# A change to a kernel

A Trainium2 kernel in Tile for eight cores. Each change is traced through the code before it is run; then its result is given, and at the end why.

## The inputs

From the reference program:

~~~python
kernel_name = 'mk_macaron_d1_jaxref_r4_77d11f'
_drawn_inputs = setup_float32
def setup_float32(seed: int=0):
    np.random.seed(seed)
    _w = jnp.asarray
    def _L0_attn_setup():
        import jax, jax.numpy as jnp
        import numpy as np
        D_MODEL = 512
        N_HEAD = 16
        HEAD_DIM = D_MODEL // N_HEAD
        SCALE = 1.0 / HEAD_DIM ** 0.5
        key = jax.random.key(0)
        kx, kq, kk, kv, ko = jax.random.split(key, 5)
        std = 1.0 / np.sqrt(D_MODEL)
        return {'x': jax.random.normal(kx, (2, 512, D_MODEL), dtype=jnp.float32), 'w_q': jax.random.normal(kq, (D_MODEL, D_MODEL), dtype=jnp.float32) * std, 'w_k': jax.random.normal(kk, (D_MODEL, D_MODEL), dtype=jnp.float32) * std, 'w_v': jax.random.normal(kv, (D_MODEL, D_MODEL), dtype=jnp.float32) * std, 'w_o': jax.random.normal(ko, (D_MODEL, D_MODEL), dtype=jnp.float32) * std}
    _L0_attn_in = _L0_attn_setup()
    def _L0_ffn_setup():
        import jax, jax.numpy as jnp
        import numpy as np
        @jax.custom_vjp
        def ste_sign(x):
            return jnp.sign(x)
        def _ste_fwd(x):
            return (jnp.sign(x), None)
        def _ste_bwd(_, g):
            return (g,)
        ste_sign.defvjp(_ste_fwd, _ste_bwd)
        D_MODEL = 512
        D_HIDDEN = 2048
        key = jax.random.key(0)
        k_x, k_up, k_dn = jax.random.split(key, 3)
        x = jax.random.normal(k_x, (2, 512, D_MODEL), dtype=jnp.float32)
        up_weight = jax.random.normal(k_up, (D_HIDDEN, D_MODEL), dtype=jnp.float32) * 0.02
        down_weight = jax.random.normal(k_dn, (D_MODEL, D_HIDDEN), dtype=jnp.float32) * 0.02
        up_scale = jnp.ones((D_HIDDEN,), dtype=jnp.float32)
        down_scale = jnp.ones((D_MODEL,), dtype=jnp.float32)
        output_scale = jnp.ones((1,), dtype=jnp.float32)
        return {'x': x, 'up_weight': up_weight, 'down_weight': down_weight, 'up_scale': up_scale, 'down_scale': down_scale, 'output_scale': output_scale}
    _L0_ffn_in = _L0_ffn_setup()
    _d = {'L0_attn_x': _L0_attn_in['x'], 'L0_attn_w_q': _L0_attn_in['w_q'], 'L0_attn_w_k': _L0_attn_in['w_k'], 'L0_attn_w_v': _L0_attn_in['w_v'], 'L0_attn_w_o': _L0_attn_in['w_o'], 'L0_ffn_up_weight': _L0_ffn_in['up_weight'], 'L0_ffn_down_weight': _L0_ffn_in['down_weight'], 'L0_ffn_up_scale': _L0_ffn_in['up_scale'], 'L0_ffn_down_scale': _L0_ffn_in['down_scale'], 'L0_ffn_output_scale': _L0_ffn_in['output_scale']}
    _x0 = _d['L0_attn_x']
    _d['L0_attn_x'] = jax.random.normal(jax.random.fold_in(jax.random.key(0), 1), (2, 2048, 512), dtype=_x0.dtype)
    del _x0
    return _d
def setup_float32(seed=0):
    import zlib
    import numpy as np
    out = dict(_drawn_inputs(seed))
    spreads = {'L0_ffn_up_scale': (1.0, 0.2), 'L0_ffn_down_scale': (1.0, 0.2)}
    factors = {'L0_attn_w_q': 8.0, 'L0_attn_w_k': 8.0, 'L0_attn_w_v': 8.0, 'L0_attn_w_o': 8.0}
    for name, (base, spread) in spreads.items():
        noise = np.random.default_rng([zlib.crc32(name.encode()), seed]).standard_normal(out[name].shape)
        drawn = base * np.exp(spread * noise) if base else spread * noise
        out[name] = jnp.asarray(drawn.astype(out[name].dtype))
    for name, factor in factors.items():
        out[name] = (out[name] * factor).astype(out[name].dtype)
    return out
def setup_inputs():
    return {k: jnp.asarray(v).astype(jnp.bfloat16) for k, v in setup_float32(0).items()}
~~~

## The kernel

This version passes the check below.

~~~python
import numpy as np
from concourse import mybir
import concourse.bass as bass
from concourse.masks import make_identity
BF = mybir.dt.bfloat16
F32 = mybir.dt.float32
ALU = mybir.AluOpType
ACTF = mybir.ActivationFunctionType
AX = mybir.AxisListType
RG = [list(range(8))]
EPS = 1e-5
ONE2 = float(np.array([0x3F803F80], dtype=np.uint32).view(np.float32)[0])
def input_shard_spec():
    a = ("core_a", "core_b", "hbm")
    return {
        "L0_attn_x": (None, a, None),
        "L0_ffn_up_weight": (a, None),
        "L0_ffn_up_scale": (a,),
        "L0_ffn_down_weight": (None, a),
        "L0_attn_w_q": (a, None),
        "L0_attn_w_k": (a, None),
        "L0_attn_w_v": (a, None),
        "L0_attn_w_o": (None, a),
    }
def kernel(tc, ins, outs):
    nc = tc.nc
    out = outs[0]
    x_d = ins["L0_attn_x"]
    with (
        tc.sbuf_pool(name="const", bufs=1) as cst,
        tc.sbuf_pool(name="wnat", bufs=1) as wnat,
        tc.sbuf_pool(name="act", bufs=2) as act,
        tc.sbuf_pool(name="work", bufs=3) as wk,
        tc.sbuf_pool(name="big", bufs=1) as big,
        tc.psum_pool(name="pu", bufs=3) as pu,
        tc.psum_pool(name="ppv", bufs=1) as ppv,
        tc.psum_pool(name="pm", bufs=1) as pm,
    ):
        nc.scalar.preload_act_table_set("natural_log_exp_and_others")
        xt = [cst.tile([128, 2, 512], BF, name=f"xt{b}") for b in range(2)]
        usc_n = wnat.tile([32, 128], BF, name="usc_n")
        os_sb = cst.tile([128, 1], BF, name="os_sb")
        wu = wnat.tile([128, 2, 512], BF, name="wu")
        wd = wnat.tile([128, 4, 256], BF, name="wd")
        wqk = wnat.tile([128, 512], BF, name="wqk")
        wv = wnat.tile([64, 512], BF, name="wv")
        wo = wnat.tile([128, 4, 64], BF, name="wo")
        nc.sync.dma_start(out=wu[:], in_=ins["L0_ffn_up_weight"].rearrange("(a p) d -> p a d", p=128))
        nc.scalar.dma_start(out=usc_n[0:2, :], in_=ins["L0_ffn_up_scale"].rearrange("(a p) -> a p", p=128))
        nc.scalar.dma_start(out=usc_n[2:6, :], in_=ins["L0_ffn_down_scale"].rearrange("(a p) -> a p", p=128))
        nc.scalar.dma_start(out=os_sb[:], in_=ins["L0_ffn_output_scale"][:].unsqueeze(0).to_broadcast([128, 1]))
        nc.sync.dma_start(out=xt[0][:], in_=x_d[0].rearrange("(t p) d -> p t d", p=128))
        nc.sync.dma_start(out=wd[:], in_=ins["L0_ffn_down_weight"].rearrange("(a p) h -> p a h", p=128))
        nc.sync.dma_start(out=wqk[0:64], in_=ins["L0_attn_w_q"][:, :])
        nc.sync.dma_start(out=wqk[64:128], in_=ins["L0_attn_w_k"][:, :])
        nc.sync.dma_start(out=wv[:], in_=ins["L0_attn_w_v"][:, :])
        nc.sync.dma_start(out=wo[:], in_=ins["L0_attn_w_o"].rearrange("(a p) e -> p a e", p=128))
        nc.sync.dma_start(out=xt[1][:], in_=x_d[1].rearrange("(t p) d -> p t d", p=128))
        ident = cst.tile([128, 128], BF, name="ident")
        make_identity(nc, ident[:])
        eps = cst.tile([128, 1], F32, name="eps")
        nc.vector.memset(eps[:], EPS)
        ones = cst.tile([128, 32], BF, name="ones")
        nc.vector.memset(ones[:], 1.0)
        qks = cst.tile([128, 1], F32, name="qks")
        nc.vector.memset(qks[0:64], 32.0 ** -0.5)
        nc.vector.memset(qks[64:128], 1.0)
        Gq = [cst.tile([128, 4, 8, 64], BF, name=f"Gq{b}") for b in range(2)]
        Gk = [cst.tile([128, 2048], BF, name=f"Gk{b}") for b in range(2)]
        Vt = [cst.tile([128, 16, 64], BF, name=f"Vt{b}") for b in range(2)]
        for b in range(2):
            for r in (32, 96):
                nc.gpsimd.memset(Gk[b][r:r + 32].bitcast(F32), ONE2)
                nc.gpsimd.memset(Gq[b][r:r + 32].rearrange("p g s t -> p (g s t)").bitcast(F32), 0.0)
        mneg = [cst.tile([128, 4, 128], BF, name=f"mneg{i}") for i in range(2)]
        for m in mneg:
            nc.gpsimd.memset(m[:], 0.0)
        uT = cst.tile([128, 2, 8, 512], BF, name="uT")
        dT = cst.tile([128, 8, 2, 512], BF, name="dT")
        wT = cst.tile([128, 8, 4, 192], BF, name="wT")
        woT = cst.tile([128, 4, 512], BF, name="woT")
        def unit(dtype=F32):
            return pu.tile([128, 1024], F32, name="u") if dtype == F32 else pu.tile([128, 2048], BF, name="u")
        def misc(dtype=F32):
            return pm.tile([128, 512], F32, name="m") if dtype == F32 else pm.tile([128, 1024], BF, name="m")
        sc_ps = misc(BF)
        nc.tensor.transpose(sc_ps[:, 0:6], usc_n[0:6, :], ident[0:6, 0:6])
        scl = cst.tile([128, 6], F32, name="scl")
        nc.vector.tensor_copy(scl[:], sc_ps[:, 0:6])
        osf = cst.tile([128, 1], F32, name="osf")
        nc.vector.tensor_copy(osf[:], os_sb[:])
        nc.vector.tensor_scalar(scl[:, 2:6], scl[:, 2:6], osf[:], 0.5, op0=ALU.mult, op1=ALU.mult)
        def ln_stats(xin):
            st = wk.tile([128, 6], F32, name="st")
            mv = wk.tile([128, 4], F32, name="mv")
            nc.vector.bn_stats(st[:], xin)
            nc.vector.bn_aggr(mv[:, 0:2], st[:])
            nc.scalar.activation(mv[:, 2:3], mv[:, 1:2], ACTF.Ln, bias=eps[:])
            nc.scalar.activation(mv[:, 3:4], mv[:, 2:3], ACTF.Exp, scale=-0.5)
            xn = wk.tile([128, 512], BF, name="xn")
            nc.vector.tensor_scalar(xn[:], xin, mv[:, 0:1], mv[:, 3:4], op0=ALU.subtract, op1=ALU.mult)
            return xn
        def ln_tr(xn, xnT_out, ps):
            for dc in range(4):
                nc.tensor.transpose(ps[:, dc * 128:(dc + 1) * 128], xn[:, dc * 128:(dc + 1) * 128], ident[:])
            nc.scalar.copy(xnT_out, ps[:, 0:512].rearrange("p (c t) -> p c t", c=4))
        def gather(dst, src, pattern, sizes=None):
            with tc.collective(replica_groups=RG, shared_outs=[dst], sems=1) as cc:
                inc = cc.remote_dma_broadcast_einops(dst, src, remote_sem=cc.sems[0], repeat=pattern, sizes=sizes)
                cc.wait_inc(cc.sems[0], inc, acquire=[dst])
        uTs = wnat.tile([128, 2, 512], BF, name="uTs")
        dTs = wnat.tile([128, 2, 512], BF, name="dTs")
        wTs = wnat.tile([128, 4, 192], BF, name="wTs")
        woTs = wnat.tile([64, 512], BF, name="woTs")
        def prep_up():
            nc.scalar.activation(wu[:], wu[:], ACTF.Sign)
            for a in range(2):
                nc.vector.tensor_scalar(wu[:, a, :], wu[:, a, :], scl[:, a:a + 1], None, op0=ALU.mult)
                ps = unit(BF)
                for dc in range(4):
                    nc.tensor.transpose(ps[:, dc * 128:(dc + 1) * 128], wu[:, a, dc * 128:(dc + 1) * 128], ident[:])
                nc.vector.tensor_copy(uTs[:, a, :], ps[:, 0:512])
                gather(uT[:, a], uTs[:, a], "R p f -> S p R f")
        def prep_dn():
            nc.scalar.activation(wd[:], wd[:], ACTF.Sign)
            for a in range(4):
                nc.vector.tensor_scalar(wd[:, a, :], wd[:, a, :], scl[:, 2 + a:3 + a], None, op0=ALU.mult)
            ps = unit(BF)
            for i in range(2):
                for a in range(4):
                    nc.tensor.transpose(ps[:, (i * 4 + a) * 128:(i * 4 + a + 1) * 128], wd[:, a, i * 128:(i + 1) * 128], ident[:])
            nc.vector.tensor_copy(dTs[:], ps[:, 0:1024].rearrange("p (i d) -> p i d", i=2))
            gather(dT[:].rearrange("p r i d -> p r (i d)"), dTs[:].rearrange("p i d -> p (i d)"), "R p f -> S p R f")
        def prep_qkv():
            ps = unit(BF)
            for dc in range(4):
                nc.tensor.transpose(ps[:, dc * 256:dc * 256 + 128], wqk[:, dc * 128:(dc + 1) * 128], ident[:])
                nc.tensor.transpose(ps[:, dc * 256 + 128:dc * 256 + 192], wv[:, dc * 128:(dc + 1) * 128], ident[0:64, 0:64])
            nc.vector.tensor_copy(wTs[:], ps[:, 0:1024].rearrange("p (c e) -> p c e", c=4)[:, :, 0:192])
            gather(wT[:].rearrange("p r c e -> p r (c e)"), wTs[:].rearrange("p c e -> p (c e)"), "R p f -> S p R f")
        def prep_wo():
            ps = unit(BF)
            for oc in range(4):
                nc.tensor.transpose(ps[0:64, oc * 128:(oc + 1) * 128], wo[:, oc, :], ident[:])
            nc.vector.tensor_copy(woTs[:], ps[0:64, 0:512])
            gather(woT[:], woTs[:], "R (j q) f -> S (R q) j f", sizes=dict(j=4))
        def ffn_up(xnT, n, hid, alloc, width):
            per = width // n
            for h0 in range(0, 16, per):
                ps = alloc()
                for i in range(per):
                    a, r = divmod(h0 + i, 8)
                    for dc in range(4):
                        nc.tensor.matmul(ps[:, i * n:(i + 1) * n], uT[:, a, r, dc * 128:(dc + 1) * 128],
                                         xnT[:, dc, :], start=dc == 0, stop=dc == 3)
                nc.scalar.activation(hid[:, h0:h0 + per, :], ps[:, 0:width].rearrange("p (k t) -> p k t", k=per), ACTF.Relu)
                yield width * 4 / 1.95
        def ffn_dn(hid, tsl, res_in, res_out, alloc):
            ps = alloc()
            for hc in range(16):
                a, r = divmod(hc, 8)
                nc.tensor.matmul(ps[:, 0:512], hid[:, hc, tsl], dT[:, r, a, :], start=hc == 0, stop=hc == 15)
                if hc % 4 == 3 and hc < 15:
                    yield 4 * 263
            nc.vector.tensor_tensor(res_out, ps[:, 0:512], res_in, op=ALU.add)
            yield 4 * 263
        x1 = [cst.tile([128, 2, 512], F32, name=f"x1_{b}") for b in range(2)]
        qk_sb = [cst.tile([128, 8, 256], BF, name=f"qk{b}") for b in range(2)]
        v_sb = [cst.tile([128, 2, 512], BF, name=f"v{b}") for b in range(2)]
        def prefix(b, alloc, width):
            xnT = act.tile([128, 4, 256], BF, name="xnT")
            xn = [ln_stats(xt[b][:, tt, :]) for tt in range(2)]
            for tt in range(2):
                ln_tr(xn[tt], xnT[:, :, tt * 128:(tt + 1) * 128], misc(BF))
                yield 264
            hid = big.tile([128, 16, 256], BF, name="hid")
            yield from ffn_up(xnT, 256, hid, alloc, width)
            xn = []
            for tt in range(2):
                yield from ffn_dn(hid, slice(tt * 128, tt * 128 + 128), xt[b][:, tt, :], x1[b][:, tt, :], alloc)
                xn.append(ln_stats(x1[b][:, tt, :]))
            for _ in range(3):
                yield 1000
            xnT2 = act.tile([128, 4, 256], BF, name="xnT")
            for tt in range(2):
                ln_tr(xn[tt], xnT2[:, :, tt * 128:(tt + 1) * 128], misc(BF))
                yield 264
            per = width // 256
            for s0 in range(0, 8, per):
                ps = alloc()
                for i in range(per):
                    for dc in range(4):
                        nc.tensor.matmul(ps[:, i * 256:(i + 1) * 256], wT[:, s0 + i, dc, 0:128], xnT2[:, dc, :],
                                         start=dc == 0, stop=dc == 3)
                nc.scalar.activation(qk_sb[b][:, s0:s0 + per, :],
                                     ps[:, 0:width].rearrange("p (k t) -> p k t", k=per), ACTF.Copy, scale=qks[:])
                yield width * 4 / 1.95
            for tt in range(2):
                ps = alloc()
                for dc in range(4):
                    nc.tensor.matmul(ps[:, 0:512], xnT2[:, dc, tt * 128:(tt + 1) * 128], wT[:, :, dc, 128:192],
                                     start=dc == 0, stop=dc == 3)
                nc.scalar.copy(v_sb[b][:, tt, :], ps[:, 0:512])
                yield 1052
            dsts = [Gq[b][0:32], Gq[b][64:96], Gk[b][0:32], Gk[b][64:96]]
            with tc.collective(replica_groups=RG, shared_outs=dsts + [Vt[b][:]], sems=1) as cc:
                inc = 0
                for n in range(4):
                    o = dsts[n] if n < 2 else dsts[n].rearrange("p (r t) -> p r t", r=8)
                    inc += cc.remote_dma_broadcast_einops(
                        o, qk_sb[b][32 * n:32 * n + 32], remote_sem=cc.sems[0],
                        rearrange="R p S (g t) -> S p g R t" if n < 2 else "R p S t -> S p R t",
                        sizes=dict(g=4) if n < 2 else None)
                inc += cc.remote_dma_broadcast_einops(Vt[b][:], v_sb[b][:], remote_sem=cc.sems[0],
                                                      rearrange="R p t (S e) -> S p (R t) e")
                cc.wait_inc(cc.sems[0], inc, acquire=dsts + [Vt[b][:]])
            yield 0
        mx_of = {}
        def s_unit(b, g, i, kc):
            if (b, g) not in mx_of:
                mx_of[(b, g)] = act.tile([128, 4, 2, 4], F32, name="mx")
            mx = mx_of[(b, g)]
            u = unit()
            for h in range(2):
                nc.tensor.matmul(u[:, h * 512:(h + 1) * 512], Gq[b][64 * h:64 * h + 64, g, 2 * i:2 * i + 2, :],
                                 Gk[b][64 * h:64 * h + 64, kc * 512:(kc + 1) * 512], start=True, stop=True)
            nc.vector.tensor_reduce(mx[:, i, :, kc], u[:].rearrange("p (h k) -> p h k", h=2), axis=AX.X, op=ALU.max)
        def s_fin(b, g):
            mx = mx_of[(b, g)]
            mn = mneg[g % 2]
            nc.vector.tensor_reduce(mn[:, :, 32::64], mx[:], axis=AX.X, op=ALU.max, negate=True)
            ps = misc()
            for i in range(4):
                nc.tensor.matmul(ps[:, i * 128:(i + 1) * 128], mn[:, i, :], ident[:], start=True, stop=True)
            for r in (32, 96):
                nc.scalar.copy(Gq[b][r:r + 32, g, :, :],
                               ps[r:r + 32, :].rearrange("p (s t) -> p s t", s=8))
        def e_unit(b, g, kt):
            u = unit()
            for h in range(2):
                nc.tensor.matmul(u[:, h * 512:(h + 1) * 512], Gk[b][64 * h:64 * h + 64, kt * 128:(kt + 1) * 128],
                                 Gq[b][64 * h:64 * h + 64, g, :, :], start=True, stop=True)
            p = wk.tile([128, 2, 512], BF, name="P", bufs=7)
            nc.scalar.activation(p[:], u[:].rearrange("p (h k) -> p h k", h=2), ACTF.Exp)
            return p
        def pv_unit(b, kt, p, acc):
            for h in range(2):
                nc.tensor.matmul(acc[32 * h:32 * h + 32, :], Vt[b][:, kt, 32 * h:32 * h + 32], p[:, h, :],
                                 start=kt == 0, stop=kt == 15)
            for h in range(2):
                nc.tensor.matmul(acc[64 + 32 * h:96 + 32 * h, :], ones[:], p[:, h, :], start=kt == 0, stop=kt == 15)
        aT = {}
        def norm_send(b, g, acc):
            rl = wk.tile([64, 512], F32, name="rl")
            ri = wk.tile([64, 512], F32, name="ri")
            nc.scalar.activation(rl[:], acc[64:128, :], ACTF.Ln)
            nc.scalar.activation(ri[:], rl[:], ACTF.Exp, scale=-1.0)
            at = wk.tile([64, 512], BF, name="at")
            nc.vector.tensor_tensor(at[:], acc[0:64, :], ri[:], op=ALU.mult)
            if g % 2 == 0:
                aT[(b, g // 2)] = cst.tile([128, 4, 128], BF, name=f"aT{b}{g // 2}")
            dst = aT[(b, g // 2)][:, :, g % 2 * 64:g % 2 * 64 + 64]
            with tc.collective(replica_groups=RG, shared_outs=[dst], sems=1) as cc:
                inc = cc.remote_dma_broadcast_einops(dst, at[:], remote_sem=cc.sems[0],
                                                     rearrange="R (j q) (S t) -> S (R q) j t", sizes=dict(j=4, S=8))
                cc.wait_inc(cc.sems[0], inc, acquire=[dst])
        def post(b, tt):
            for _ in range(3):
                yield 1000
            ps = misc()
            a = aT[(b, tt)]
            for j in range(4):
                nc.tensor.matmul(ps[:], a[:, j, :], woT[:, j, :], start=j == 0, stop=j == 3)
            x2 = act.tile([128, 512], F32, name="x2")
            nc.vector.tensor_tensor(x2[:], ps[:], x1[b][:, tt, :], op=ALU.add)
            xn = ln_stats(x2[:])
            yield 1052
            for _ in range(3):
                yield 1000
            xnT = act.tile([128, 4, 128], BF, name="xnT3")
            ln_tr(xn, xnT[:], misc(BF))
            yield 264
            hid = act.tile([128, 16, 128], BF, name="hid3")
            yield from ffn_up(xnT, 128, hid, misc, 512)
            o = act.tile([128, 512], BF, name="o")
            yield from ffn_dn(hid, slice(0, 128), x2[:], o[:], misc)
            ev = big.tile([128, 8, 512], BF, name="ev", bufs=2)
            gather(ev[:], o[:], "R p f -> S p R f")
            nc.sync.dma_start(out=out[b].rearrange("(r t p) d -> t p r d", r=8, t=2)[tt], in_=ev[:])
            yield 0
        prep_up()
        prep_dn()
        prep_qkv()
        for _ in prefix(0, unit, 1024):
            pass
        prep_wo()
        groups = [(b, g) for b in range(2) for g in range(4)]
        fillers = []
        p1 = prefix(1, misc, 512)
        fillers.append(p1)
        def fill(ns):
            while ns > 0 and fillers:
                try:
                    ns -= next(fillers[0])
                except StopIteration:
                    fillers.pop(0)
        with tc.manual_schedule(engines={mybir.EngineType.PE}):
            for k in range(16):
                s_unit(0, 0, k // 4, k % 4)
                if k >= 4:
                    fill(800)
            s_fin(0, 0)
            pend = []
            BLK = 2
            for n, (b, g) in enumerate(groups):
                acc = ppv.tile([128, 512], F32, name="acc")
                nxt = groups[n + 1] if n + 1 < len(groups) else None
                if nxt == (1, 0):
                    while p1 in fillers:
                        fill(1)
                prev = []
                for s in range(16):
                    if nxt is not None:
                        s_unit(nxt[0], nxt[1], s // 4, s % 4)
                    prev.append((s, e_unit(b, g, s)))
                    if s % BLK == BLK - 1:
                        while len(prev) > 1:
                            kt, p = prev.pop(0)
                            pv_unit(b, kt, p, acc)
                    if s % 2 == 1:
                        fill(1000)
                while prev:
                    kt, p = prev.pop(0)
                    pv_unit(b, kt, p, acc)
                if nxt is not None:
                    s_fin(*nxt)
                norm_send(b, g, acc)
                if g % 2 == 1:
                    fillers.append(post(b, g // 2))
            while fillers:
                fill(1)
~~~

## The check

Each version is built for the chip and then run in the instruction-level simulator with its race detector on. The run must end, and the outputs must be finite and agree with the reference within bounds. A version can fail by a data race, a semaphore race, a deadlock, NaN or inf, wrong values, a read of memory that it has not written, or a refusal by the build. The simulator fills memory that was never written with NaN and refuses most reads of bytes that still belong to an earlier tile. Tile gives a tile its slot at its first write; tiles of one tag take their slots in the order in which the code first writes them, while other ready work may be reordered; a deadlock over slots is found when the kernel is built.

## Change 1, to the kernel above

~~~diff
--- before.py
+++ after.py
@@ -1,3 +1,4 @@
+import itertools
 import numpy as np
 from concourse import mybir
 import concourse.bass as bass
@@ -32,11 +33,11 @@
         tc.sbuf_pool(name="act", bufs=2) as act,
         tc.sbuf_pool(name="work", bufs=3) as wk,
         tc.sbuf_pool(name="big", bufs=1) as big,
-        tc.psum_pool(name="pu", bufs=3) as pu,
+        tc.psum_pool(name="psa", bufs=3) as psa,
+        tc.psum_pool(name="pea", bufs=3) as pea,
         tc.psum_pool(name="ppv", bufs=1) as ppv,
         tc.psum_pool(name="pm", bufs=1) as pm,
     ):
-        nc.scalar.preload_act_table_set("natural_log_exp_and_others")
         xt = [cst.tile([128, 2, 512], BF, name=f"xt{b}") for b in range(2)]
         usc_n = wnat.tile([32, 128], BF, name="usc_n")
         os_sb = cst.tile([128, 1], BF, name="os_sb")
@@ -45,11 +46,14 @@
         wqk = wnat.tile([128, 512], BF, name="wqk")
         wv = wnat.tile([64, 512], BF, name="wv")
         wo = wnat.tile([128, 4, 64], BF, name="wo")
-        nc.sync.dma_start(out=wu[:], in_=ins["L0_ffn_up_weight"].rearrange("(a p) d -> p a d", p=128))
+        up_r = ins["L0_ffn_up_weight"].rearrange("(a p) d -> p a d", p=128)
+        nc.sync.dma_start(out=wu[:, 0, :], in_=up_r[:, 0, :])
         nc.scalar.dma_start(out=usc_n[0:2, :], in_=ins["L0_ffn_up_scale"].rearrange("(a p) -> a p", p=128))
+        nc.sync.dma_start(out=wu[:, 1, :], in_=up_r[:, 1, :])
         nc.scalar.dma_start(out=usc_n[2:6, :], in_=ins["L0_ffn_down_scale"].rearrange("(a p) -> a p", p=128))
-        nc.scalar.dma_start(out=os_sb[:], in_=ins["L0_ffn_output_scale"][:].unsqueeze(0).to_broadcast([128, 1]))
         nc.sync.dma_start(out=xt[0][:], in_=x_d[0].rearrange("(t p) d -> p t d", p=128))
+        nc.scalar.preload_act_table_set("natural_log_exp_and_others")
+        nc.sync.dma_start(out=os_sb[:], in_=ins["L0_ffn_output_scale"][:].unsqueeze(0).to_broadcast([128, 1]))
         nc.sync.dma_start(out=wd[:], in_=ins["L0_ffn_down_weight"].rearrange("(a p) h -> p a h", p=128))
         nc.sync.dma_start(out=wqk[0:64], in_=ins["L0_attn_w_q"][:, :])
         nc.sync.dma_start(out=wqk[64:128], in_=ins["L0_attn_w_k"][:, :])
@@ -68,21 +72,32 @@
         Gq = [cst.tile([128, 4, 8, 64], BF, name=f"Gq{b}") for b in range(2)]
         Gk = [cst.tile([128, 2048], BF, name=f"Gk{b}") for b in range(2)]
         Vt = [cst.tile([128, 16, 64], BF, name=f"Vt{b}") for b in range(2)]
-        for b in range(2):
+        mneg = [cst.tile([128, 4, 128], BF, name=f"mneg{i}") for i in range(2)]
+        warm = cst.tile([128, 512], BF, name="warm")
+        nc.vector.memset(warm[:].bitcast(F32), 0.0)
+        def aug_fill(b):
             for r in (32, 96):
+                nc.gpsimd.memset(Gq[b][r:r + 32].rearrange("p g s t -> p (g s t)").bitcast(F32), 0.0)
                 nc.gpsimd.memset(Gk[b][r:r + 32].bitcast(F32), ONE2)
-                nc.gpsimd.memset(Gq[b][r:r + 32].rearrange("p g s t -> p (g s t)").bitcast(F32), 0.0)
-        mneg = [cst.tile([128, 4, 128], BF, name=f"mneg{i}") for i in range(2)]
-        for m in mneg:
-            nc.gpsimd.memset(m[:], 0.0)
+        def warm_up(n):
+            for _ in range(n):
+                ps = misc()
+                nc.tensor.matmul(ps[:], warm[:, 0:128], warm[:], start=True, stop=True)
         uT = cst.tile([128, 2, 8, 512], BF, name="uT")
         dT = cst.tile([128, 8, 2, 512], BF, name="dT")
         wT = cst.tile([128, 8, 4, 192], BF, name="wT")
         woT = cst.tile([128, 4, 512], BF, name="woT")
-        def unit(dtype=F32):
-            return pu.tile([128, 1024], F32, name="u") if dtype == F32 else pu.tile([128, 2048], BF, name="u")
+        def sbank(dtype=F32):
+            return psa.tile([128, 512], F32, name="s") if dtype == F32 else psa.tile([128, 1024], BF, name="s")
+        def ebank(dtype=F32):
+            return pea.tile([128, 512], F32, name="e") if dtype == F32 else pea.tile([128, 1024], BF, name="e")
         def misc(dtype=F32):
             return pm.tile([128, 512], F32, name="m") if dtype == F32 else pm.tile([128, 1024], BF, name="m")
+        def cycle(*fs):
+            it = itertools.cycle(fs)
+            return lambda dtype=F32: next(it)(dtype)
+        unit = cycle(sbank, ebank)
+        warm_up(10)
         sc_ps = misc(BF)
         nc.tensor.transpose(sc_ps[:, 0:6], usc_n[0:6, :], ident[0:6, 0:6])
         scl = cst.tile([128, 6], F32, name="scl")
@@ -144,8 +159,9 @@
                 nc.tensor.transpose(ps[0:64, oc * 128:(oc + 1) * 128], wo[:, oc, :], ident[:])
             nc.vector.tensor_copy(woTs[:], ps[0:64, 0:512])
             gather(woT[:], woTs[:], "R (j q) f -> S (R q) j f", sizes=dict(j=4))
-        def ffn_up(xnT, n, hid, alloc, width):
-            per = width // n
+        def ffn_up(xnT, n, hid, alloc, both=False):
+            per = 512 // n
+            k = 0
             for h0 in range(0, 16, per):
                 ps = alloc()
                 for i in range(per):
@@ -153,55 +169,69 @@
                     for dc in range(4):
                         nc.tensor.matmul(ps[:, i * n:(i + 1) * n], uT[:, a, r, dc * 128:(dc + 1) * 128],
                                          xnT[:, dc, :], start=dc == 0, stop=dc == 3)
-                nc.scalar.activation(hid[:, h0:h0 + per, :], ps[:, 0:width].rearrange("p (k t) -> p k t", k=per), ACTF.Relu)
-                yield width * 4 / 1.95
-        def ffn_dn(hid, tsl, res_in, res_out, alloc):
+                    if (i + 1) * n == 256:
+                        yield 526
+                src = ps[:].rearrange("p (k t) -> p k t", k=per)
+                if both and k % 2:
+                    nc.vector.tensor_scalar_max(hid[:, h0:h0 + per, :], src, 0.0)
+                else:
+                    nc.scalar.activation(hid[:, h0:h0 + per, :], src, ACTF.Relu)
+                k += 1
+                yield 526
+        def ffn_dn(hid, tsl, res_in, res_out, alloc, cols=slice(0, 512)):
             ps = alloc()
+            n = cols.stop - cols.start
             for hc in range(16):
                 a, r = divmod(hc, 8)
-                nc.tensor.matmul(ps[:, 0:512], hid[:, hc, tsl], dT[:, r, a, :], start=hc == 0, stop=hc == 15)
-                if hc % 4 == 3 and hc < 15:
-                    yield 4 * 263
-            nc.vector.tensor_tensor(res_out, ps[:, 0:512], res_in, op=ALU.add)
-            yield 4 * 263
+                nc.tensor.matmul(ps[:, 0:n], hid[:, hc, tsl], dT[:, r, a, cols], start=hc == 0, stop=hc == 15)
+                if hc % 2 == 1 and hc < 15:
+                    yield n * 1.03
+            nc.vector.tensor_tensor(res_out, ps[:, 0:n], res_in, op=ALU.add)
+            yield n * 1.03
         x1 = [cst.tile([128, 2, 512], F32, name=f"x1_{b}") for b in range(2)]
         qk_sb = [cst.tile([128, 8, 256], BF, name=f"qk{b}") for b in range(2)]
         v_sb = [cst.tile([128, 2, 512], BF, name=f"v{b}") for b in range(2)]
-        def prefix(b, alloc, width):
+        def prefix(b, alloc, both=False):
             xnT = act.tile([128, 4, 256], BF, name="xnT")
             xn = [ln_stats(xt[b][:, tt, :]) for tt in range(2)]
             for tt in range(2):
-                ln_tr(xn[tt], xnT[:, :, tt * 128:(tt + 1) * 128], misc(BF))
+                ln_tr(xn[tt], xnT[:, :, tt * 128:(tt + 1) * 128], alloc(BF))
                 yield 264
-            hid = big.tile([128, 16, 256], BF, name="hid")
-            yield from ffn_up(xnT, 256, hid, alloc, width)
+            hid = big.tile([128, 16, 256], BF, name="hid", bufs=2)
+            yield from ffn_up(xnT, 256, hid, alloc, both)
             xn = []
             for tt in range(2):
                 yield from ffn_dn(hid, slice(tt * 128, tt * 128 + 128), xt[b][:, tt, :], x1[b][:, tt, :], alloc)
                 xn.append(ln_stats(x1[b][:, tt, :]))
-            for _ in range(3):
-                yield 1000
+            yield -3000
             xnT2 = act.tile([128, 4, 256], BF, name="xnT")
             for tt in range(2):
-                ln_tr(xn[tt], xnT2[:, :, tt * 128:(tt + 1) * 128], misc(BF))
+                ln_tr(xn[tt], xnT2[:, :, tt * 128:(tt + 1) * 128], alloc(BF))
                 yield 264
-            per = width // 256
-            for s0 in range(0, 8, per):
+            yield -800
+            for s0 in range(0, 8, 2):
                 ps = alloc()
-                for i in range(per):
+                for i in range(2):
                     for dc in range(4):
                         nc.tensor.matmul(ps[:, i * 256:(i + 1) * 256], wT[:, s0 + i, dc, 0:128], xnT2[:, dc, :],
                                          start=dc == 0, stop=dc == 3)
-                nc.scalar.activation(qk_sb[b][:, s0:s0 + per, :],
-                                     ps[:, 0:width].rearrange("p (k t) -> p k t", k=per), ACTF.Copy, scale=qks[:])
-                yield width * 4 / 1.95
+                    if i == 0:
+                        yield 526
+                src, dst = ps[:].rearrange("p (k t) -> p k t", k=2), qk_sb[b][:, s0:s0 + 2, :]
+                if both and s0 % 4:
+                    nc.vector.tensor_scalar(dst, src, qks[:], None, op0=ALU.mult)
+                else:
+                    nc.scalar.activation(dst, src, ACTF.Copy, scale=qks[:])
+                yield 526
             for tt in range(2):
                 ps = alloc()
                 for dc in range(4):
                     nc.tensor.matmul(ps[:, 0:512], xnT2[:, dc, tt * 128:(tt + 1) * 128], wT[:, :, dc, 128:192],
                                      start=dc == 0, stop=dc == 3)
+                    if dc == 1:
+                        yield 526
                 nc.scalar.copy(v_sb[b][:, tt, :], ps[:, 0:512])
-                yield 1052
+                yield 526
             dsts = [Gq[b][0:32], Gq[b][64:96], Gk[b][0:32], Gk[b][64:96]]
             with tc.collective(replica_groups=RG, shared_outs=dsts + [Vt[b][:]], sems=1) as cc:
                 inc = 0
@@ -220,11 +250,12 @@
             if (b, g) not in mx_of:
                 mx_of[(b, g)] = act.tile([128, 4, 2, 4], F32, name="mx")
             mx = mx_of[(b, g)]
-            u = unit()
-            for h in range(2):
-                nc.tensor.matmul(u[:, h * 512:(h + 1) * 512], Gq[b][64 * h:64 * h + 64, g, 2 * i:2 * i + 2, :],
+            u = [sbank(), sbank()]
+            for h in range(2):
+                nc.tensor.matmul(u[h][:], Gq[b][64 * h:64 * h + 64, g, 2 * i:2 * i + 2, :],
                                  Gk[b][64 * h:64 * h + 64, kc * 512:(kc + 1) * 512], start=True, stop=True)
-            nc.vector.tensor_reduce(mx[:, i, :, kc], u[:].rearrange("p (h k) -> p h k", h=2), axis=AX.X, op=ALU.max)
+            for h in range(2):
+                nc.vector.tensor_reduce(mx[:, i, h, kc:kc + 1], u[h][:], axis=AX.X, op=ALU.max)
         def s_fin(b, g):
             mx = mx_of[(b, g)]
             mn = mneg[g % 2]
@@ -236,12 +267,13 @@
                 nc.scalar.copy(Gq[b][r:r + 32, g, :, :],
                                ps[r:r + 32, :].rearrange("p (s t) -> p s t", s=8))
         def e_unit(b, g, kt):
-            u = unit()
-            for h in range(2):
-                nc.tensor.matmul(u[:, h * 512:(h + 1) * 512], Gk[b][64 * h:64 * h + 64, kt * 128:(kt + 1) * 128],
+            u = [ebank(), ebank()]
+            for h in range(2):
+                nc.tensor.matmul(u[h][:], Gk[b][64 * h:64 * h + 64, kt * 128:(kt + 1) * 128],
                                  Gq[b][64 * h:64 * h + 64, g, :, :], start=True, stop=True)
-            p = wk.tile([128, 2, 512], BF, name="P", bufs=7)
-            nc.scalar.activation(p[:], u[:].rearrange("p (h k) -> p h k", h=2), ACTF.Exp)
+            p = wk.tile([128, 2, 512], BF, name="P", bufs=8)
+            for h in range(2):
+                nc.scalar.activation(p[:, h, :], u[h][:], ACTF.Exp)
             return p
         def pv_unit(b, kt, p, acc):
             for h in range(2):
@@ -264,78 +296,128 @@
                 inc = cc.remote_dma_broadcast_einops(dst, at[:], remote_sem=cc.sems[0],
                                                      rearrange="R (j q) (S t) -> S (R q) j t", sizes=dict(j=4, S=8))
                 cc.wait_inc(cc.sems[0], inc, acquire=[dst])
-        def post(b, tt):
-            for _ in range(3):
-                yield 1000
-            ps = misc()
+        def post(b, tt, alloc, last=False):
+            yield -4000
+            ps = alloc()
             a = aT[(b, tt)]
             for j in range(4):
                 nc.tensor.matmul(ps[:], a[:, j, :], woT[:, j, :], start=j == 0, stop=j == 3)
+                if j == 1:
+                    yield 526
             x2 = act.tile([128, 512], F32, name="x2")
             nc.vector.tensor_tensor(x2[:], ps[:], x1[b][:, tt, :], op=ALU.add)
             xn = ln_stats(x2[:])
-            yield 1052
-            for _ in range(3):
-                yield 1000
+            yield 526
+            yield -3500
             xnT = act.tile([128, 4, 128], BF, name="xnT3")
-            ln_tr(xn, xnT[:], misc(BF))
+            ln_tr(xn, xnT[:], alloc(BF))
             yield 264
+            yield -600
             hid = act.tile([128, 16, 128], BF, name="hid3")
-            yield from ffn_up(xnT, 128, hid, misc, 512)
+            yield from ffn_up(xnT, 128, hid, alloc, last)
             o = act.tile([128, 512], BF, name="o")
-            yield from ffn_dn(hid, slice(0, 128), x2[:], o[:], misc)
-            ev = big.tile([128, 8, 512], BF, name="ev", bufs=2)
-            gather(ev[:], o[:], "R p f -> S p R f")
-            nc.sync.dma_start(out=out[b].rearrange("(r t p) d -> t p r d", r=8, t=2)[tt], in_=ev[:])
+            ov = out[b].rearrange("(r t p) d -> t p r d", r=8, t=2)[tt]
+            ev = big.tile([128, 8, 512], BF, name="ev", bufs=1)
+            if last:
+                for c in range(2):
+                    cs = slice(c * 256, c * 256 + 256)
+                    oc = act.tile([128, 256], BF, name=f"oc{c}", bufs=1)
+                    evc = big.tile([128, 8, 256], BF, name=f"evc{c}")
+                    yield from ffn_dn(hid, slice(0, 128), x2[:, cs], oc[:], alloc, cs)
+                    gather(evc[:], oc[:], "R p f -> S p R f")
+                    nc.sync.dma_start(out=ov[:, :, cs], in_=evc[:])
+            else:
+                yield from ffn_dn(hid, slice(0, 128), x2[:], o[:], alloc)
+                gather(ev[:], o[:], "R p f -> S p R f")
+                nc.sync.dma_start(out=ov, in_=ev[:])
             yield 0
-        prep_up()
-        prep_dn()
-        prep_qkv()
-        for _ in prefix(0, unit, 1024):
-            pass
-        prep_wo()
+        NS = 16
+        class Filler:
+            def __init__(self):
+                self.q, self.credit, self.wait = [], 0.0, 0.0
+            def run(self, ns, now=0):
+                self.credit += ns
+                self.wait -= now
+                while self.q and self.credit > 0 and self.wait <= 0:
+                    try:
+                        d = next(self.q[0])
+                    except StopIteration:
+                        self.q.pop(0)
+                        continue
+                    if d < 0:
+                        self.wait = -d
+                    else:
+                        self.credit -= d
+                self.credit = min(self.credit, 0.0) if not self.q or self.wait > 0 else self.credit
+            def drain(self, gen=None):
+                while self.q and (gen is None or gen in self.q):
+                    self.wait = 0
+                    self.run(1, 0)
+        fl = Filler()
         groups = [(b, g) for b in range(2) for g in range(4)]
-        fillers = []
-        p1 = prefix(1, misc, 512)
-        fillers.append(p1)
-        def fill(ns):
-            while ns > 0 and fillers:
-                try:
-                    ns -= next(fillers[0])
-                except StopIteration:
-                    fillers.pop(0)
+        sseq = [(b, g, k) for b, g in groups for k in range(16)]
+        LEAD = 2
+        def s_step(t):
+            if t < len(sseq):
+                b, g, k = sseq[t]
+                s_unit(b, g, k // 4, k % 4)
+                if k == 15:
+                    return b, g
+            return None
         with tc.manual_schedule(engines={mybir.EngineType.PE}):
-            for k in range(16):
-                s_unit(0, 0, k // 4, k % 4)
-                if k >= 4:
-                    fill(800)
-            s_fin(0, 0)
-            pend = []
-            BLK = 2
-            for n, (b, g) in enumerate(groups):
-                acc = ppv.tile([128, 512], F32, name="acc")
-                nxt = groups[n + 1] if n + 1 < len(groups) else None
-                if nxt == (1, 0):
-                    while p1 in fillers:
-                        fill(1)
-                prev = []
-                for s in range(16):
-                    if nxt is not None:
-                        s_unit(nxt[0], nxt[1], s // 4, s % 4)
-                    prev.append((s, e_unit(b, g, s)))
-                    if s % BLK == BLK - 1:
-                        while len(prev) > 1:
-                            kt, p = prev.pop(0)
-                            pv_unit(b, kt, p, acc)
-                    if s % 2 == 1:
-                        fill(1000)
-                while prev:
-                    kt, p = prev.pop(0)
-                    pv_unit(b, kt, p, acc)
-                if nxt is not None:
-                    s_fin(*nxt)
-                norm_send(b, g, acc)
-                if g % 2 == 1:
-                    fillers.append(post(b, g // 2))
-            while fillers:
-                fill(1)
+            prep_up()
+            warm_up(6)
+            prep_dn()
+            prep_qkv()
+            prep_wo()
+            aug_fill(0)
+            for m in mneg:
+                nc.gpsimd.memset(m[:].rearrange("p a b -> p (a b)").bitcast(F32), 0.0)
+            aug_fill(1)
+            p1 = prefix(1, cycle(misc, ebank))
+            fl.q.append(p1)
+            for d in prefix(0, unit, True):
+                if d < 0:
+                    fl.run(-d, 1e9)
+            fl.run(3000, 1e9)
+            fins = []
+            for t in range(16 + LEAD):
+                f = s_step(t)
+                fl.run(850, 1150)
+                if f:
+                    s_fin(*f)
+            ets = [(n, s) for n in range(8) for s in range(16)]
+            pend, accs = [], {}
+            fin = []
+            def pv_pop(keep):
+                while len(pend) > keep:
+                    n, s, p = pend.pop(0)
+                    b, g = groups[n]
+                    if s == 0:
+                        accs[n] = ppv.tile([128, 512], F32, name="acc")
+                    pv_unit(b, s, p, accs[n])
+                    if s == 15:
+                        norm_send(b, g, accs[n])
+                        if g % 2 == 1:
+                            last = (b, g) == (1, 3)
+                            fl.q.append(post(b, g // 2, tail if b == 1 else misc, last))
+            tail = cycle(misc, sbank)
+            for t, (n, s) in enumerate(ets):
+                st = t + 16 + LEAD
+                if st < len(sseq) and sseq[st] == (1, 0, 0):
+                    fl.drain(p1)
+                f = s_step(st)
+                pend.append((n, s, e_unit(*groups[n], s)))
+                if f:
+                    fin.append(f)
+                if s % 2 == 0:
+                    if s >= 4:
+                        pv_pop(1)
+                    elif s == 2:
+                        pv_pop(3)
+                else:
+                    while fin:
+                        s_fin(*fin.pop(0))
+                    fl.run(700, 2800)
+            pv_pop(0)
+            fl.drain()
~~~

### Trace

1. Hunks in order.
 - Pools: `pu` (3 × two banks) becomes `psa` (3) and `pea` (3), one bank per tile; `ppv` and `pm` stay at one each.
 - Loads: `wu` is split in two; `os_sb` and the table preload move.
 - `aug_fill`, `warm`, `warm_up`, `sbank`, `ebank`, `cycle` are new.
 - `ffn_up` and the qk/v loops now yield inside an open tile, and `ffn_dn` does so more often.
 - `prefix` takes `alloc` for everything; `hid` has two slots.
 - `s_unit`/`e_unit` use two single banks; `P` has 8 slots.
 - `post` takes `alloc`, with a split tail for `last`.
 - `Filler` with credit and wait replaces `fill`; the prep work moves inside `manual_schedule` on PE.

2. PSUM space: 3+3+1+1 = 8 banks, the full 8 of the core. It fits.

3. SBUF space per partition: `cst` about 99.3 KiB including `warm`, `wnat` 13.3, `act` about 21.5 with `oc0/oc1`, `wk` about 34.5 with `P` at 16, `big` 32 (`hid` 16, `ev` 8, `evc0/1` 8). That is about 201 of roughly 208 KiB, so it fits.

4. New operands. `tensor_scalar_max` and `tensor_scalar` read one PSUM tensor and write bf16 SBUF, which VectorE may do. `mx[:, i, h, kc:kc + 1]` is a [128,1] output of a free-axis max, legal. `warm` is set before the warm matmuls. `aug_fill(0)` and `aug_fill(1)` precede `prefix(0)`'s collective and every `s_unit` in code order, so the rows 32/96 are written before they are read.

5. Slots of `xn` (three). At `prefix(0)`'s `yield -3000`, its two second-norm `xn` are live while p1 writes two more. The fourth needs a slot, and PE runs p1's first `ln_tr` ahead of p1's second, so the third tile's slot frees in time. Slots come from a free pool, so this does not cycle. The same holds for one filler `ebank` held beside the two of an `e_unit`: three slots suffice.

6. The single `pm` slot. `s_fin` does `ps = misc()` and writes it on PE. A filler may also hold a `misc` tile across a yield: `ffn_dn` yields at `if hc % 2 == 1 and hc < 15`. Can `s_fin` come between? The older code had the same shape, so its counts matter: its 12 calls of `fill(800)` ran one (264+264+1050), seven up tiles and exactly four `ffn_dn` yields, closing the tile before `s_fin(0, 0)`; group 0's eight calls ran four `ffn_dn` yields, three pauses and the transposes with one up tile, closed again; later groups end likewise between tiles. Its safety rests on that count, so the new count has to be run.

7. p1 uses `cycle(misc, ebank)`. In `prefix(0)`, run(3000): 264, 264, five 526 yields, credit -158. run(800): two yields, -410. run(3000): five, -40; 12 of 16 up yields done, none open. First loop at 850 per step: t=0,1 finish up; t=2 to 6 the first `ffn_dn` (8 yields of 527.36), credit -412.88; t=7 to 11 the second, -381.76; t=12 meets -3000, credit 0; t=13,14 wait; t=15 does both transposes and meets -800. `s_fin(0, 0)` follows with `misc` closed. t=16, 17 do two qk tiles, credit -404.

8. Main loop, run(700, 2800) at odd s. `st = t + 18`, so k==15 falls at t = 13, 29, 45, 61, ..., all s=13, and `s_fin` runs before that step's `fl.run`. t=1: third qk tile open (-230); t=3 closed; t=5 fourth; t=7 v open on `misc`; t=9 closed; t=11 second v closed (-412). At t=13 `misc` is free, `s_fin` is fine, and p1 ends. So at t=46 `fl.drain(p1)` does nothing.

9. `post(0, 0)`: at t=30 `pv_pop(1)` leaves one entry; at t=34 (s=2) `pend` holds t=30..34 and `pv_pop(3)` pops 30 and 31, the latter s=15 of group (0,1). `tail if b == 1 else misc` gives plain `misc`. Runs:
 - t=35: -4000, credit 0. t=37: wait 1200. t=39: wait -1600, two yields, -352; tile closed.
 - t=41: 348, meets -3500, credit 0. t=43: wait 700. t=45: `s_fin` with `misc` free; then the run does 264 and meets -600, credit 0.
 - t=47: up tile 0 closed, -352. t=49: tile 1 open, -178. t=51: closed, -4. t=53: tile 2 closed, -356. t=55: tile 3 open, -182. t=57: closed, -8.
 - t=59: credit 692; `ffn_dn` takes its `misc` tile; yields after hc=1 (164.64) and hc=3 (-362.72). It stops with 4 of 16 matmuls issued.

10. At t=61, st=79 is `(1, 0, 15)`. `while fin: s_fin(*fin.pop(0))` runs before `fl.run(700, 2800)`. Its first matmul writes a new tile of tag `m` in the one-slot `pm`. The slot is held by `ffn_dn`'s tile, released only after `nc.vector.tensor_tensor(res_out, ps[:, 0:n], ...)`, which needs the matmuls hc=4..15. Those come later in code, and `manual_schedule` for PE keeps code order. PE cannot pass `s_fin`'s matmul, and that matmul waits for PE's own later work: a cycle.

11. Could reordering elsewhere free the slot? The accumulation's remaining matmuls are all on PE, so no freedom of the other engines helps. Both tiles bear name `m`, so no other slot serves. The credit arithmetic is plain Python at trace time, so the state is the same on every schedule.

12. Remaining places: the `last` tail uses `oc0/oc1` and `evc0/evc1` with separate collectives and disjoint columns of `x2` and `out`, ordered by the tile dependencies. `ev` with one slot waits for its previous store. Neither comes before step 10.

13. Weighing: the one finding is the slot cycle on `pm` at t=61, certain by count and detectable at build time before any value is computed. Nothing earlier was found to refuse the build or race. The forecast is a deadlock.

Verdict before the run: it deadlocks (chance of passing: 6 in 100).

### Result

The version deadlocked.

~~~text
concourse.bass_interp.DeadlockException: Deadlock detected!
Tile m_2097 (needed by I-2098, InstMatmult from kernel.py::265) is waiting for a slot of tag 'm' (without tag= or offset=, a tile's tag is its name) of pool 'pm' (bufs=1); all of that tag's slots are held by m_2057.
If the tiles on a line above must be live at the same time, raise bufs= for their tag or give some of them another tag.
Core 0, ins I-2099, InstMatmult from kernel.py::265 deadlocked waiting for instruction I-2098, InstMatmult from kernel.py::265 to start in instruction I-2099
Core 0, ins I-2100, InstMatmult from kernel.py::265 deadlocked waiting for instruction I-2098, InstMatmult from kernel.py::265 to start in instruction I-2100
Core 0, ins I-2102, InstTensorCopy from kernel.py::267 deadlocked waiting for instruction I-2099, InstMatmult from kernel.py::265 to complete in instruction I-2102
Core 0, ins I-2102, InstTensorCopy from kernel.py::267 deadlocked waiting for instruction I-2101, InstMatmult from kernel.py::265 to complete in instruction I-2102
Core 0, ins I-2102, InstTensorCopy from kernel.py::267 deadlocked waiting for instruction I-2100, InstMatmult 
~~~

## Trying a fix

Step 10 found this fault: m_2097, needed by I-2098 at kernel.py::265, is the `misc()` tile of `s_fin`; m_2057, holding the only slot of `pm`, is likely the open tile of `ffn_dn`. The message is cut at its end. `s_fin` needs a slot no paused filler can exhaust.

~~~diff
--- before.py
+++ after.py
@@ -261,5 +261,5 @@
             mn = mneg[g % 2]
             nc.vector.tensor_reduce(mn[:, :, 32::64], mx[:], axis=AX.X, op=ALU.max, negate=True)
-            ps = misc()
+            ps = sbank()
             for i in range(4):
                 nc.tensor.matmul(ps[:, i * 128:(i + 1) * 128], mn[:, i, :], ident[:], start=True, stop=True)
~~~

A paused filler holds at most one tile, so at least two of the three `psa` slots serve `s_fin` and each `s_unit` pair, whose releases need no later PE work. Only fillers then share `misc` in the main loops, one at a time. PSUM stays at eight banks and the values are unchanged. What remains is a second fault the deadlock hid, most likely in the split tail with its unwritten `o` and `ev` tiles. Chance of passing: 85 in 100.

The patched version passed the check.

The pass confirms that `s_fin` drawing on `psa` ends the deadlock; the patched version was not run on a chip. The "second fault" that the forecast thought possible did not show. The patch cures the fault and keeps the change's yields inside open tiles. It gives up some slack: `s_fin` now takes a `psa` slot from `s_unit`. Closing the filler's tile before `s_fin` should also do, by the same rule, at the cost of the finer pausing at those points; that was not run.

## Why change 1 failed

A tile of a one-slot tag must be released before another tile of that tag is written; in a fixed engine order, work that releases it may not stand behind that write. The rule comes from the message and from PE's code order. Before the change, the `fill` counts left each filler tile closed at `s_fin`. The build stops while the instructions are being ordered, so no program exists and nothing reaches a chip.

The trace in hindsight. The forecast was right, by the right cause. Steps 9 and 10 decided it, and the recount gives the same state; the gap of 40 between the two tile ids fits exactly. Step 6 has one false detail: "the transposes with one up tile"; after the second transpose in group 0 comes the first qk tile, from `wT`, also closed, so its conclusion stands. The trace named no second fault, and the patched version showed none. Its pass agrees with the SBUF sum and `xn` slots of steps 3 and 5.

To carry over. When filler code in a fixed engine order gains yields inside an open tile, replay its credit to every point where other code takes the same one-slot tag, and check that no filler tile of that tag is open there with its releasing work still to come in that order.
